# Channel pair products split into 64-row half blocks, with the layer-0 covariance layout and its symmetric fill-in reworked to match

A Trainium2 kernel in Tile, reviewed for correctness before it was run.

## The reference

~~~python
import numpy as np
import jax
import jax.numpy as jnp
def _softmax(x, axis=-1):
    return jax.nn.softmax(x, axis=axis)
def _gelu(x):
    return jax.nn.gelu(x, approximate=True)
def _silu(x):
    return jax.nn.silu(x)
def _sigmoid(x):
    return jax.nn.sigmoid(x)
def _layernorm(x, axis=-1, eps=1e-5):
    m = jnp.mean(x, axis=axis, keepdims=True)
    v = jnp.var(x, axis=axis, keepdims=True)
    return (x - m) / jnp.sqrt(v + eps)
def _scatter_add(tgt, idx, src, axis=0):
    return tgt.at[idx].add(src)
def _segment_sum(src, seg, n):
    return jax.ops.segment_sum(src, seg, n)
kernel_name = 'mk_conv_preact_d2_conv_nchw256_c8e142'
def setup_inputs(seed: int = 0):
    np.random.seed(seed)
    _w = jnp.asarray
    def _rec_inputs():
        import jax
        import jax.numpy as jnp
        _gk = jax.random.key(seed)
        x = -0.0003482 + 1 * jax.random.normal(jax.random.fold_in(_gk, 1), (8, 256, 96, 96), jnp.float32)
        return x
    x = _rec_inputs()
    def _L0_conv_setup():
        import jax, jax.numpy as jnp
        import numpy as np
        NUM_HEADS = 8
        EPS = 1e-12
        def pconv(x, w, b=None):
            y = jnp.einsum('bchw,oc->bohw', x, w)
            if b is not None:
                y = y + b[None, :, None, None]
            return y
        def l2_normalize_lastdim(z):
            n = jnp.sqrt(jnp.sum(jnp.real(z * jnp.conj(z)), axis=-1, keepdims=True))
            return z / jnp.maximum(n, EPS)
        key = jax.random.key(seed)
        ks = jax.random.split(key, 9)
        b, c, h, w = (8, 256, 96, 96)
        scale = 0.02
        x = jax.random.normal(ks[0], (b, c, h, w), dtype=jnp.float32)
        w1 = jax.random.normal(ks[1], (c, c), dtype=jnp.float32) * scale
        b1 = jax.random.normal(ks[2], (c,), dtype=jnp.float32) * scale
        w2 = jax.random.normal(ks[3], (c, c), dtype=jnp.float32) * scale
        b2 = jax.random.normal(ks[4], (c,), dtype=jnp.float32) * scale
        w3 = jax.random.normal(ks[5], (c, c), dtype=jnp.float32) * scale
        b3 = jax.random.normal(ks[6], (c,), dtype=jnp.float32) * scale
        w_out = jax.random.normal(ks[7], (c, c), dtype=jnp.float32) * scale
        temperature = jnp.ones((NUM_HEADS, 1, 1), dtype=jnp.float32)
        return {'x': x, 'w1': w1, 'b1': b1, 'w2': w2, 'b2': b2, 'w3': w3, 'b3': b3, 'w_out': w_out, 'temperature': temperature}
    _L0_conv_all = _L0_conv_setup()
    _L0_conv_in = {k: v for k, v in _L0_conv_all.items() if k in ('w1', 'b1', 'w2', 'b2', 'w3', 'b3', 'w_out', 'temperature', )}
    del _L0_conv_all
    def _L1_conv_setup():
        import jax, jax.numpy as jnp
        import numpy as np
        EPS = 1e-06
        key = jax.random.key(seed)
        ks = jax.random.split(key, 7)
        B, C, H, W = (8, 256, 128, 128)
        ratio = 8
        d = C // ratio
        x = jax.random.normal(ks[0], (B, C, H, W), dtype=jnp.float32)
        Wq = jax.random.normal(ks[1], (d, C), dtype=jnp.float32) * 0.05
        bq = jax.random.normal(ks[2], (d,), dtype=jnp.float32) * 0.05
        Wk = jax.random.normal(ks[3], (d, C), dtype=jnp.float32) * 0.05
        bk = jax.random.normal(ks[4], (d,), dtype=jnp.float32) * 0.05
        Wv = jax.random.normal(ks[5], (C, C), dtype=jnp.float32) * 0.05
        bv = jax.random.normal(ks[6], (C,), dtype=jnp.float32) * 0.05
        return {'x': x, 'Wq': Wq, 'bq': bq, 'Wk': Wk, 'bk': bk, 'Wv': Wv, 'bv': bv}
    _L1_conv_all = _L1_conv_setup()
    _L1_conv_in = {k: v for k, v in _L1_conv_all.items() if k in ('Wq', 'bq', 'Wk', 'bk', 'Wv', 'bv', )}
    del _L1_conv_all
    return {
        "x": x,
        "L0_conv_w1": _L0_conv_in["w1"],
        "L0_conv_b1": _L0_conv_in["b1"],
        "L0_conv_w2": _L0_conv_in["w2"],
        "L0_conv_b2": _L0_conv_in["b2"],
        "L0_conv_w3": _L0_conv_in["w3"],
        "L0_conv_b3": _L0_conv_in["b3"],
        "L0_conv_w_out": _L0_conv_in["w_out"],
        "L0_conv_temperature": _L0_conv_in["temperature"],
        "L1_conv_Wq": _L1_conv_in["Wq"],
        "L1_conv_bq": _L1_conv_in["bq"],
        "L1_conv_Wk": _L1_conv_in["Wk"],
        "L1_conv_bk": _L1_conv_in["bk"],
        "L1_conv_Wv": _L1_conv_in["Wv"],
        "L1_conv_bv": _L1_conv_in["bv"],
    }
def reference(x, L0_conv_w1, L0_conv_b1, L0_conv_w2, L0_conv_b2, L0_conv_w3, L0_conv_b3, L0_conv_w_out, L0_conv_temperature, L1_conv_Wq, L1_conv_bq, L1_conv_Wk, L1_conv_bk, L1_conv_Wv, L1_conv_bv):
    import jax
    import jax.numpy as jnp
    def _L0_conv_ref(x, w1, b1, w2, b2, w3, b3, w_out, temperature):
        import jax, jax.numpy as jnp
        import numpy as np
        NUM_HEADS = 8
        EPS = 1e-12
        def pconv(x, w, b=None):
            y = jnp.einsum('bchw,oc->bohw', x, w)
            if b is not None:
                y = y + b[None, :, None, None]
            return y
        def l2_normalize_lastdim(z):
            n = jnp.sqrt(jnp.sum(jnp.real(z * jnp.conj(z)), axis=-1, keepdims=True))
            return z / jnp.maximum(n, EPS)
        b, c, h, w = x.shape
        head = NUM_HEADS
        cp = c // head
        hw = h * w
        q_f = jnp.fft.fft2(pconv(x, w1, b1), axes=(-2, -1))
        k_f = jnp.fft.fft2(pconv(x, w2, b2), axes=(-2, -1))
        v_f = jnp.fft.fft2(pconv(x, w3, b3), axes=(-2, -1))
        q_f = q_f.reshape(b, head, cp, hw)
        k_f = k_f.reshape(b, head, cp, hw)
        v_f = v_f.reshape(b, head, cp, hw)
        q_f = l2_normalize_lastdim(q_f)
        k_f = l2_normalize_lastdim(k_f)
        attn = jnp.einsum('bhcn,bhdn->bhcd', q_f, k_f) * temperature[None].astype(q_f.dtype)
        attn = jax.lax.complex(jax.nn.softmax(jnp.real(attn), axis=-1), jax.nn.softmax(jnp.imag(attn), axis=-1))
        out = jnp.einsum('bhcd,bhdn->bhcn', attn, v_f)
        out = jnp.abs(jnp.fft.ifft2(out, axes=(-2, -1)))
        out = out.reshape(b, c, h, w)
        return pconv(out, w_out)
    def _L1_conv_ref(x, Wq, bq, Wk, bk, Wv, bv):
        import jax, jax.numpy as jnp
        import numpy as np
        EPS = 1e-06
        B, C, H, W = x.shape
        N = H * W
        xf = x.reshape(B, C, N)
        q = jax.nn.softplus(jnp.einsum('dc,bcn->bnd', Wq, xf) + bq)
        k = jax.nn.softplus(jnp.einsum('dc,bcn->bdn', Wk, xf) + bk[None, :, None])
        v = jnp.einsum('ec,bcn->ben', Wv, xf) + bv[None, :, None]
        attn_map = jnp.einsum('bdn,ben->bde', k, v)
        k_sum = jnp.sum(k, axis=-1) + EPS
        norm = 1.0 / jnp.einsum('bnd,bd->bn', q, k_sum)
        out = jnp.einsum('bnd,bde,bn->ben', q, attn_map, norm)
        return out.reshape(B, C, H, W)
    def _gn(v, G=32, eps=1e-5):
        B_, C_, H_, W_ = v.shape
        g = v.reshape(B_, G, C_ // G, H_, W_)
        m = jnp.mean(g, axis=(2, 3, 4), keepdims=True)
        s = jnp.var(g, axis=(2, 3, 4), keepdims=True)
        return ((g - m) / jnp.sqrt(s + eps)).reshape(v.shape)
    def _ln_c(v, eps=1e-6):
        m = jnp.mean(v, axis=1, keepdims=True)
        s = jnp.var(v, axis=1, keepdims=True)
        return (v - m) / jnp.sqrt(s + eps)
    def _ln_t(v, eps=1e-5):
        m = jnp.mean(v, axis=-1, keepdims=True)
        s = jnp.var(v, axis=-1, keepdims=True)
        return (v - m) / jnp.sqrt(s + eps)
    def _to_tokens(v):
        B_, C_, H_, W_ = v.shape
        return v.reshape(B_, C_, H_ * W_).transpose(0, 2, 1)
    def _from_tokens(t, like):
        B_, C_, H_, W_ = like.shape
        return t.transpose(0, 2, 1).reshape(B_, C_, H_, W_)
    x = x + _L0_conv_ref(_gn(x), L0_conv_w1, L0_conv_b1, L0_conv_w2, L0_conv_b2, L0_conv_w3, L0_conv_b3, L0_conv_w_out, L0_conv_temperature)
    x = x + _L1_conv_ref(_gn(x), L1_conv_Wq, L1_conv_bq, L1_conv_Wk, L1_conv_bk, L1_conv_Wv, L1_conv_bv)
    return x
~~~

## The kernel before

This version passed the check below.

Parts that the change does not touch are left out, as marked.

~~~python
from contextlib import ExitStack
from math import pi, sin
import concourse.bass as bass
import concourse.tile as tile
from concourse import mybir
from concourse.masks import make_identity
from concourse._compat import with_exitstack
F32 = mybir.dt.float32
AF = mybir.ActivationFunctionType
ALU = mybir.AluOpType
AX = mybir.AxisListType
P = 128
KC = 2
HEAD = 32
D = 32
ROWS = 8
TR = 4
G = 4
NB8 = 8
NZ = 33
NH = 8
GN_EPS = 1e-5
NORM_EPS = 1e-12
KSUM_EPS = 1e-6
@with_exitstack
def two_layer_kernel(ctx: ExitStack, tc: tile.TileContext, x, w1t, b1, w2t, b2, w3, b3, wot, temp,
                     wqt, bq, wkt, bk, wvt, bv, gavg, gmat, tmat, out):
    nc = tc.nc
    B, C, H, W = x.shape
    HW = H * W
    NT = H // ROWS
    TW = ROWS * W
    CH = 384
    PR = CH // W
    NC = HW // CH
    NB = 4
    NS = NC // NB
    HB = W // 2
    AW = HW + 16
    LO = AW - 2 * NS * CH
    NG = H // 2 // G
    NQ = W // 32
    assert C == KC * P and H == W and TW == 2 * CH and NT == 2 * NS and NC == 2 * NT and W <= P and NG % 2 == 0 and TR == G
    assert C == 32 * NB8 and W == 32 * NQ and PR * W == CH and HB % PR == 0 and NG * 2 * G == H
    const = ctx.enter_context(tc.tile_pool(name="const", bufs=1))
    one = ctx.enter_context(tc.tile_pool(name="one", bufs=1))
    two = ctx.enter_context(tc.tile_pool(name="two", bufs=2))
    four = ctx.enter_context(tc.tile_pool(name="four", bufs=4))
    ring = ctx.enter_context(tc.tile_pool(name="ring", bufs=5))
    psum = ctx.enter_context(tc.tile_pool(name="psum", bufs=5, space=bass.MemoryType.PSUM))
    dram = ctx.enter_context(tc.tile_pool(name="dram", bufs=1, space=bass.MemoryType.DRAM))
    pacc = ctx.enter_context(tc.tile_pool(name="pacc", bufs=3, space=bass.MemoryType.PSUM))
    x_v = x.rearrange("b (k p) h w -> b p k (h w)", p=P)
    out_v = out.rearrange("b (k p) h w -> b p k (h w)", p=P)
    arenas = [const.tile([P, KC, AW], F32, name=f"arena{i}") for i in range(2)]
    def x_of(b):
        return arenas[b % 2]
    def y_of(b):
        return arenas[1 - b % 2]
    def acc_tile(name):
        return pacc.tile([P, 512], F32, tag="acc", name=name)
    def ring_tile(name):
        return ring.tile([P, 2 * NQ * (C + 2)], F32, tag="ring", name=name)
    def ps_tile(name):
        return psum.tile([P, 512], F32, tag="ps", name=name)
    def load_x(b, t):
        nc.sync.dma_start(out=x_of(b)[:, :, t * TW:(t + 1) * TW], in_=x_v[b, :, :, t * TW:(t + 1) * TW])
    SG = NB8 * 2 * W
    TO = 2 * SG + 4
    def staged(b, v, at=0):
        return x_of(b)[:, v % 2, at * SG:at * SG + SG + at]
    def turned(b):
        return [x_of(b)[:, c, TO:TO + 2 * NQ * C].rearrange("p (q r n) -> p q r n", q=NQ, r=2) for c in range(2)]
    def load_grouped(b, v):
        xs = x[b].rearrange("(c i) h w -> i c h w", i=32)
        if 2 * v == NG:
            m = H // 2
            f, g = (staged(b, v, i)[:, 0:C].rearrange("p (c w) -> p c w", c=NB8) for i in range(2))
            for q in range(NQ):
                s = slice(32 * q, 32 * q + 32)
                n = 32 if q else 31
                o = W + 1 - 32 * (q + 1)
                nc.sync.dma_start(out=f[s], in_=xs[:, :, m, s])
                nc.sync.dma_start(out=g[s, :, 0:n], in_=xs[:, :, m, o:o + n])
            return
        f, g = (staged(b, v, i)[:, 0:SG].rearrange("p (c w) -> p c w", c=NB8) for i in range(2))
        for a in range(G):
            h, s = 2 * (G * v + a), slice(32 * a, 32 * a + 32)
            nc.sync.dma_start(out=f[s], in_=xs[:, :, h:h + 2].rearrange("p c r w -> p c (r w)"))
            if h:
# ... lines 91 to 96 left out
    ident = const.tile([P, P], F32, name="ident")
    make_identity(nc, ident)
    ones = const.tile([P, P], F32, name="ones")
    nc.vector.memset(ones, 1.0)
    mask4 = const.tile([P, D + 4], F32, name="mask4")
    nc.vector.memset(mask4, 0.0)
    gsel = const.tile([P, NZ, 4], F32, name="gsel")
    nc.vector.memset(gsel, 0.0)
    esel = const.tile([P, 4], F32, name="esel")
    nc.vector.memset(esel, 0.0)
    for j in range(4):
        s = slice(32 * j, 32 * j + 32)
        nc.vector.memset(mask4[s, 4 + j:5 + j], 1.0)
        nc.vector.memset(mask4[s, 12 + j:D + 4:4], 1.0)
        nc.vector.memset(esel[s, j:j + 1], 1.0 / HEAD)
    rep4 = const.tile([P, P], F32, name="rep4")
    sel8 = const.tile([P, 8 * D], F32, name="sel8")
    NX = 4
    WI = 15
    xT = const.tile([P, NX, 2, C + 2], F32, name="xT")
    gavg_sb = const.tile([P, P], F32, name="gavg_sb")
    gri = setup[:, 6 * W:6 * W + 2 * P]
    pw = const.tile([P, 1], F32, name="pw")
    nc.vector.memset(pw, 1.0)
    nc.vector.memset(pw[0:32], 0.5 ** 0.5)
    hw2 = const.tile([P, 1], F32, name="hw2")
    nc.vector.memset(hw2, -2.0 * HW)
    for m in range(KC):
        nc.vector.memset(hw2[32 * m:32 * m + 1], 2.0 * HW)
    epsb = const.tile([P, 1], F32, name="epsb")
    nc.vector.memset(epsb, GN_EPS)
    wo = const.tile([P, KC, C], F32, name="wo")
    wo_v = wot.rearrange("(n q) o -> q n o", q=HEAD)
    wkq0 = const.tile([P, KC, 2, D], F32, name="wkq0")
    b12 = const.tile([P, 2, P], F32, name="b12")
    b3col = const.tile([P, KC], F32, name="b3col")
    bkq4 = const.tile([P, 2], F32, name="bkq4")
    tcol = const.tile([P, KC], F32, name="tcol")
    def load_small():
        nc.gpsimd.memset(b12[0:64], 0.0)
        yield
        for c, v in enumerate((b1, b2)):
            for m in range(KC):
                nc.sync.dma_start(out=b12[32 * m:32 * m + 1, c, :], in_=v[m * P:(m + 1) * P].unsqueeze(0))
        yield
        for c, v in enumerate((bk, bq)):
            nc.sync.dma_start(out=bkq4[:, c:c + 1], in_=bass.AP(v.tensor, v.offset, [[0, 4], [1, 32], [1, 1]]))
        for k in range(KC):
            nc.sync.dma_start(out=tcol[:, k:k + 1], in_=bass.AP(temp.tensor, temp.offset + 4 * k, [[1, 4], [0, HEAD], [1, 1]]))
        yield
        for c, v in enumerate((wkt, wqt)):
            nc.sync.dma_start(out=wkq0[:, :, c, :], in_=v.rearrange("(k p) o -> p k o", p=P))
        nc.sync.dma_start(out=b3col, in_=b3.rearrange("(k p) -> p k", p=P))
        yield
        nc.sync.dma_start(out=wo[:, 0, :], in_=bass.AP(wot.tensor, wot.offset, [[C, 16], [HEAD * C, NH], [1, C]]))
        for j in range(16):
            nc.sync.dma_start(out=wo[NH * j:NH * j + NH, 1, :], in_=wo_v[HEAD - j if j else 16])
            if j % 4 == 3:
                yield
    csn = const.tile([P, 3, H], F32, name="csn")
    N = H // 2
# ... lines 158 to 163 left out
    rt = dram.tile([H, 2 * W], F32, name="rt")
    NP = NG
    RW = TR * (W + 2) + P - W
    rx = dram.tile([NP + 1, W, RW], F32, name="rx")
    xtd = dram.tile([2, NG // 2, P, 2 * NQ * C], F32, name="xtd")
    xtm = dram.tile([W, C], F32, name="xtm")
    def tables():
        pcs = ps_tile("pcs")
        for c in range(2):
            nc.tensor.matmul(pcs[0:H, c:c + 1], lhsT=csn[0:1, c, :], rhs=ones[0:1, 0:1], start=True, stop=True)
# ... lines 174 to 186 left out
        v = rt[0:N + 1, 1:]
        nc.sync.dma_start(out=rows[:, :, 1:W + 1], in_=bass.AP(v.tensor, v.offset, [[1, W], [2 * W, N + 1], [1, W]]))
        nc.scalar.copy(rows[:, :, 0:1], csn[0:W, 2, 0:N + 1].unsqueeze(2))
        nc.scalar.mul(rows[:, :, W + 1:W + 2], csn[0:W, 2, 0:N + 1].unsqueeze(2), -1.0)
        nc.scalar.copy(big[:, (N + 1) * (W + 2):], csn[0:W, 2, 0:P - W])
        yield
        for q in range(NQ):
            s = slice(32 * q, 32 * q + 32)
            v = big[s, 0:NP * TR * (W + 2)]
            src = bass.AP(v.tensor, v.offset, [list(v.ap[0]), [TR * (W + 2), NP], [1, RW]])
            nc.sync.dma_start(out=rx[0:NP].rearrange("i (j q) w -> q j i w", q=NQ)[q], in_=src)
        nc.sync.dma_start(out=rx[NP][:, 0:P + 2], in_=big[:, N * (W + 2):N * (W + 2) + P + 2])
# ... lines 199 to 201 left out
        for j in range(4):
# ... lines 203 to 205 left out
            nc.vector.tensor_copy(gsel[:, 32, j:j + 1], gri[:, o + 16:o + 17])
        nc.vector.reduce_sum(rep4[:, 0:D], ident.rearrange("p (j d) -> p d j", d=D), axis=AX.X)
        for j in range(1, 4):
            nc.vector.tensor_copy(rep4[:, 32 * j:32 * j + 32], rep4[:, 0:D])
        nc.vector.tensor_copy(sel8.rearrange("p (i d) -> p i d", d=D), rep4[:, 0:8].unsqueeze(2).to_broadcast([P, 8, D]))
        nc.vector.tensor_scalar_mul(csn[:, 0:2, N + 1:H], csn[:, 0:2, N + 1:H], -1.0)
        yield from load_small()
    def tm_tile(name):
        return four.tile([P, 2 * (C + 2)], F32, tag="tm", name=name)[0:W, 0:RW]
    def stats_chunk(st, b, c, k):
        nc.vector.bn_stats(out=st[:, k, c, :], in_=x_of(b)[:, k, c * CH:(c + 1) * CH])
    def new_stats(name):
        return one.tile([P, KC, NC, 6], F32, tag="st", name=name)
    def aggregate(mv, st, k):
        nc.vector.bn_aggr(out=mv[:, k, :], in_=st[:, k, :, :].rearrange("p n s -> p (n s)"))
    def group_norm(mv, name, first=2):
        yield first
        pm = ps_tile(f"gm_{name}")
        nc.tensor.matmul(pm[:, 0:KC], lhsT=gavg_sb, rhs=mv[:, :, 0], start=True, stop=True)
        pv = ps_tile(f"gv_{name}")
        nc.tensor.matmul(pv[:, 0:KC], lhsT=gavg_sb, rhs=mv[:, :, 1], start=True, stop=False)
        dm = two.tile([P, KC], F32, tag="dm", name=f"dm_{name}")
        nc.vector.tensor_sub(dm, mv[:, :, 0], pm[:, 0:KC])
        dv = two.tile([P, KC], F32, tag="dv", name=f"dv_{name}")
        nc.scalar.activation(dv, dm, AF.Square)
        nmean = two.tile([P, KC], F32, tag="nmean", name=f"nmean_{name}")
        nc.vector.tensor_scalar_mul(nmean, pm[:, 0:KC], -1.0)
        yield 1
        nc.tensor.matmul(pv[:, 0:KC], lhsT=gavg_sb, rhs=dv, start=False, stop=True)
        sd = two.tile([P, KC], F32, tag="sd", name=f"sd_{name}")
        nc.scalar.activation(sd, pv[:, 0:KC], AF.Sqrt, bias=epsb)
        rstd = two.tile([P, KC], F32, tag="rstd", name=f"rstd_{name}")
        nc.vector.reciprocal(rstd, sd)
        return nmean, rstd, dm
    s0 = {}
    R2 = 0.5 ** 0.5
# ... lines 242 to 255 left out
    def first_loads():
        nc.sync.dma_start(out=t0[:, 0:2 * W], in_=tmat[0, :, W:3 * W])
        x0 = x_of(0)
        def load(lo, hi):
            nc.sync.dma_start(out=x0[:, :, lo * W:hi * W], in_=x_v[0, :, :, lo * W:hi * W])
        for lo, hi in ((0, 4), (H - 4, H), (4, 8), (H - 8, H - 4), (8, 16), (H - 16, H - 8)):
            load(lo, hi)
        yield
        load(16, 24)
        yield
        for lo in (H - 24, 24, H - 32):
            load(lo, lo + 8)
        yield
        for t in range(4, NT // 2):
# ... lines 270 to 272 left out
    def first_sums():
        b = 0
        x0 = x_of(0)
        acc = [acc_tile(f"acc{c}_{b}") for c in range(2)]
        CB = C + 2
        NU = H // 4
        eos, gs = {}, {}
        xr = x0[:, :, 0:HW].rearrange("p k (h w) -> p k h w", w=W)
        def mirrored(u):
            nr = 2 if u < NU else 1
            g = two.tile([P, CH], F32, tag="v16", name=f"g_{b}_{u}")[:, 0:KC * nr * W].rearrange("p (k r w) -> p k r w", k=KC, r=nr)
            h = H - 2 * u
            parts = [(g, xr[:, :, h:h - nr:-1])] if u else [(g[:, :, r:r + 1], xr[:, :, (H - r) % H:(H - r) % H + 1]) for r in range(nr)]
            for to, v in parts:
                nc.scalar.copy(to[:, :, :, 1:W], v[:, :, :, W - 1:0:-1])
                nc.scalar.copy(to[:, :, :, 0:1], v[:, :, :, 0:1])
            return g
        def turn(u):
# ... lines 291 to 295 left out
            for c in range(2):
                pt = ps_tile(f"x_{b}_{u}_{c}")
                for r in range(nr):
                    for k in range(KC):
                        v = g[:, k, r, :] if c else xr[:, k, 2 * u + r, :]
                        nc.tensor.transpose(pt[0:W, r * C + k * P:r * C + (k + 1) * P], v, ident)
                copy = nc.vector.tensor_copy if c else nc.scalar.copy
                copy(t[:, c * N2:c * N2 + nr * C], pt[0:W, 0:nr * C])
        def pair(u):
            nr = 2 if u < NU else 1
            eo = ring_tile(f"eo_{b}_{u}")[0:W, 0:2 * nr * CB].rearrange("p (q c n) -> p q c n", q=nr, c=2)
            f, g = (place(u)[:, c * N2:c * N2 + nr * C].rearrange("p (r n) -> p r n", r=nr) for c in range(2))
            e, o = (eo[:, :, c, 1:C + 1] for c in range(2))
            nc.gpsimd.memset(eo[:, :, :, 0:CB:CB - 1], 1.0 if u < NU else R2)
            if u in (0, NU):
                nc.gpsimd.memset(eo[:, 0, :, 0:CB:CB - 1], R2)
                nc.vector.tensor_scalar_mul(o[:, 0], g[:, 0], R2)
                nc.vector.scalar_tensor_tensor(e[:, 0], in0=f[:, 0], scalar=R2, in1=o[:, 0], op0=ALU.mult, op1=ALU.add)
                nc.vector.scalar_tensor_tensor(o[:, 0], in0=f[:, 0], scalar=R2, in1=o[:, 0], op0=ALU.mult, op1=ALU.subtract)
                e, o, f, g = (v[:, 1:] for v in (e, o, f, g))
            if u < NU:
                nc.gpsimd.tensor_add(e, f, g)
                nc.vector.tensor_sub(o, f, g)
            eos[u] = eo
        gs[0] = mirrored(0)
        turn(0)
        turn(1)
        pair(0)
        yield
        for u in range(NU + 1):
            if u + 2 <= NU:
                turn(u + 2)
            if u < NU:
                pair(u + 1)
            eo = eos.pop(u)
            for q in range(2 if u < NU else 1):
                products(acc, eo, q, W, u == 0 and q == 0, u == NU)
            yield
        s0[b] = acc, weights(b)
    def weights(b):
        wl = ring_tile(f"wl_{b}")[:, 0:6 * C].rearrange("p (k o) -> p k o", k=KC)
        for o, v in enumerate((w1t, w2t, w3)):
            nc.sync.dma_start(out=wl[:, :, o * C:(o + 1) * C], in_=v.rearrange("(k p) o -> p k o", p=P))
        return wl
    def products(acc, eo, q, np_, first, last):
        for c in range(2):
            for m in range(KC):
                nc.tensor.matmul(acc[c][:, m * (C + 1):m * (C + 1) + C + 1 - m * P],
                                 lhsT=eo[0:np_, q, c, 1 + m * P:1 + (m + 1) * P],
                                 rhs=eo[0:np_, q, c, m * (P + 1):C + 1 + m], start=(first and m == 0), stop=last,
                                 skip_group_check=True)
    def pair_sums(b):
        ready = {}
        def prepare(key, step):
            if key in (("turn", 10), ("pair", 10), ("turn", 11), ("turn", 12)):
                held[key] = step()
            else:
                finish(step())
        def make(u):
            ready[u] = pair(u)
            yield
        acc = [acc_tile(f"acc{c}_{b}") for c in range(2)]
        CB = C + 2
        wrap = two.tile([P, 2 * NB8], F32, tag="wrap", name=f"wrap_{b}")
        def turn_blocks(u):
            v, r = divmod(u, 2)
            t = turned(b)
            if u == NG:
                f, g = (staged(b, v, i)[0:W, 0:C].rearrange("p (c w) -> p c w", c=NB8) for i in range(2))
                nc.vector.tensor_copy(g[0:32, :, 31:32], f[0:32, :, 0:1])
                for i, src in enumerate((f, g[:, :, ::-1])):
                    nc.vector.transpose(out=t[i][0:W, 0, 0].rearrange("p (c i) -> p c i", c=NB8), in_=src)
                nc.sync.dma_start(out=xtm, in_=t[0][0:W, 0, 0])
                return
# ... lines 370 to 375 left out
            g = x_of(b)[:, v % 2, o:o + SG].rearrange("p (c n) -> p c n", c=NB8)[:, :, W - 1::-1]
            for i, src in enumerate((f[:, :, r], g)):
                nc.vector.transpose(out=t[i][:, :, r].rearrange("p q (c i) -> p q c i", c=NB8),
                                    in_=src.rearrange("p c (q w) -> p q c w", q=NQ))
# ... lines 380 to 385 left out
        def pair(u):
            eo = ring_tile(f"eo_{b}_{u}").rearrange("p (q c n) -> p q c n", q=NQ, c=2)
            nq, np_ = (NQ, P) if u < NG else (1, W)
            ft, gt = (t[0:np_, 0:nq, u % 2] for t in turned(b))
            e, o = (eo[0:np_, 0:nq, c, 1:C + 1] for c in range(2))
            (nc.gpsimd if u < NG else nc.vector).memset(eo[0:np_, 0:nq, :, 0:CB:CB - 1], 1.0 if u < NG else R2)
            if u == 0:
                nc.gpsimd.memset(eo[0:32, 0:nq, :, 0:CB:CB - 1], R2)
            if u in (0, NG):
                w = R2 if u else pw
# ... lines 396 to 401 left out
            else:
                nc.gpsimd.tensor_add(e, ft, gt)
                (nc.gpsimd if b and u % 2 else nc.vector).tensor_sub(o, ft, gt)
            return eo, nq, np_
        finish(turn_blocks(0))
        finish(make(0))
        finish(turn_blocks(1))
        if b:
            finish(make(1))
        yield
        for u in range(NG + 1):
            eo, nq, np_ = ready.pop(u)
            for q in range(nq):
                if q == 0 and u < NG and u + 1 not in ready:
                    prepare(("pair", u + 1), lambda u=u: make(u + 1))
                if q == 1 and u + 2 <= NG:
                    prepare(("turn", u + 2), lambda u=u: turn_blocks(u + 2))
                if (u, q) == (NG - 1, 1):
                    wl = weights(b)
                products(acc, eo, q, np_, u == 0 and q == 0, u == NG)
                yield
        s0[b] = acc, wl
    y0 = {}
    m0 = {}
    def attention(b):
        acc, wl = s0.pop(b)
        w12, w3n = wl[:, :, 0:2 * C], wl[:, :, 2 * C:3 * C]
        scr = [ring_tile(f"scr{i}_{b}") for i in range(3)]
        CW = 3 * P
        odd = scr[2][:, 4 * C:4 * C + CW]
        nc.scalar.copy(odd, acc[1][:, 1:CW + 1])
        mv = two.tile([P, KC, 2], F32, tag="mv", name=f"mv_a{b}")
        nc.vector.tensor_scalar_mul(mv[:, :, 0], acc[0][:, 0:CW + 2:CW + 1], 1.0 / HW)
        cov = scr[2][:, 0:4 * C].rearrange("p (c n) -> p c n", c=2)
        nc.vector.tensor_add(cov[:, 0, 0:CW], acc[0][:, 1:CW + 1], odd)
        yield 2
        dg = scr[1][:, 6 * P:8 * P].rearrange("p (k n) -> p k n", k=KC)
        nc.vector.tensor_mul(dg, cov[:, 0, 0:4 * P].rearrange("p (k n) -> p k n", k=KC)[:, :, 0:P],
                             ident.unsqueeze(1).to_broadcast([P, KC, P]))
        ss = two.tile([P, KC, 2], F32, tag="ss", name=f"ss_{b}")
        nc.vector.reduce_sum(ss[:, :, 0], dg, axis=AX.X)
        yield 1
        nc.vector.tensor_sub(cov[:, 1, 0:CW], acc[0][:, 1:CW + 1], odd)
        at = scr[1][:, 6 * P:6 * P + KC * (NZ + 3) * NH].rearrange("p (m n h) -> p m n h", m=KC, h=NH)
        nc.gpsimd.memset(at, 0.0)
        nc.vector.tensor_mul(ss[:, :, 1], mv[:, :, 0], mv[:, :, 0])
        nc.vector.scalar_tensor_tensor(mv[:, :, 1], in0=ss[:, :, 0], scalar=0.5 / HW, in1=ss[:, :, 1],
                                       op0=ALU.mult, op1=ALU.subtract)
        nc.vector.tensor_scalar_max(mv[:, :, 1], mv[:, :, 1], 0.0)
        nmean, rstd, dm = yield from group_norm(mv, f"a{b}", 3)
        dmm = two.tile([P, KC, 2], F32, tag="dmm", name=f"dmm_{b}")
        for c, v in enumerate((dm, mv[:, :, 0])):
            nc.vector.tensor_mul(dmm[:, :, c], v, rstd)
        yield 4
        pb = ps_tile(f"qkm_{b}")
        for k in range(KC):
            for m in range(KC):
                nc.tensor.matmul(pb[32 * m:32 * m + 2, 0:2 * P], lhsT=dmm[:, k, :],
                                 rhs=w12[:, k, :].rearrange("p (c n) -> p c n", c=2)[:, :, m * P:(m + 1) * P],
                                 start=(k == 0), stop=(k == KC - 1), skip_group_check=True)
        yield 1
        qkm = [scr[1][32 * m:32 * m + 2, 0:6 * P].rearrange("p (i c n) -> p i c n", i=3, c=2) for m in range(KC)]
        for m in range(KC):
            nc.vector.tensor_add(qkm[m][:, 0], b12[32 * m:32 * m + 2],
                                 pb[32 * m:32 * m + 2, 0:2 * P].rearrange("p (c n) -> p c n", c=2))
        yield 1
        for m in range(KC):
            nc.scalar.activation(qkm[m][:, 1], qkm[m][:, 0], AF.Copy, scale=hw2[32 * m:32 * m + 2])
            nc.vector.scalar_tensor_tensor(qkm[m][:, 2], in0=qkm[m][:, 0], scalar=hw2[32 * m:32 * m + 2], in1=qkm[m][:, 0],
                                           op0=ALU.mult, op1=ALU.mult)
        yield 1
        pt = ps_tile(f"covT_{b}")
        nc.tensor.transpose(pt[:, 0:P], cov[:, 1, P:2 * P], ident)
        nc.scalar.activation(cov[:, 1, CW:CW + P], pt[:, 0:P], AF.Copy, scale=rstd[:, 1:2])
        nc.vector.tensor_scalar_mul(cov[:, 0, 0:P], cov[:, 0, 0:P], rstd[:, 0:1])
        nc.vector.tensor_scalar(cov[:, 0, P:2 * P], cov[:, 0, P:2 * P], scalar1=rstd[:, 0:1], scalar2=2.0,
                                op0=ALU.mult, op1=ALU.mult)
        nc.vector.tensor_scalar_mul(cov[:, 0, 2 * P:CW], cov[:, 0, 2 * P:CW], rstd[:, 1:2])
        def block(c, k, m):
            i = (0, 1, 3, 2)[2 * k + m] * P
            return cov[:, c, i:i + P]
        yield 3
        prod = scr[0][:, 0:4 * C].rearrange("p (k n) -> p k n", k=KC)
        for m in range(KC):
            pv = ps_tile(f"cw_{b}_{m}")
            for k in range(m + 1):
                nc.tensor.matmul(pv, lhsT=block(0, k, m), rhs=w12[:, k, :], start=(k == 0), stop=(k == m))
            nc.vector.scalar_tensor_tensor(prod[:, m, :], in0=pv, scalar=rstd[:, m:m + 1], in1=w12[:, m, :],
                                           op0=ALU.mult, op1=ALU.mult)
            r = slice(32 * m, 32 * m + 2)
            part = prod[r, 0, :].rearrange("p (c n) -> p c n", c=2)[:, :, m * P:(m + 1) * P]
            nc.vector.tensor_add(part, part, qkm[m][:, 2])
            v = cov[:, 1, 0:C] if m == 0 else cov[:, 1, C:CW]
            nc.scalar.activation(v, v, AF.Copy, scale=rstd[:, m:m + 1])
            yield 1
        pu = ps_tile(f"cw2_{b}")
        for m in range(KC):
            for k in range(KC):
                nc.tensor.matmul(pu[:, m * C:(m + 1) * C], lhsT=block(1, k, m), rhs=w12[:, k, C:2 * C],
                                 start=(k == 0), stop=(k == KC - 1))
        cw2 = scr[2][:, 4 * C:6 * C].rearrange("p (k n) -> p k n", k=KC)
        for m in range(KC):
            nc.scalar.activation(cw2[:, m, :], pu[:, m * C:(m + 1) * C], AF.Copy, scale=rstd[:, m:m + 1])
        yield 2
        lg = [acc_tile(f"lg{m}_{b}")[:, 0:P] for m in range(KC)]
        for m in range(KC):
            r = slice(m * P, (m + 1) * P)
            for k in range(KC):
                nc.tensor.matmul(lg[m], lhsT=w12[:, k, r], rhs=cw2[:, k, r], start=(k == 0), stop=False)
            nc.tensor.matmul(lg[m], lhsT=qkm[m][:, 1, 0], rhs=qkm[m][:, 0, 1], start=False, stop=True)
            yield 1
        pk = ps_tile(f"ssk_{b}")
        for k in range(KC):
            nc.tensor.matmul(pk[:, 0:C], lhsT=ones, rhs=prod[:, k, C:2 * C], start=(k == 0), stop=(k == KC - 1))
        rk = scr[0][:, 4 * C:5 * C]
        nc.scalar.activation(rk, pk[:, 0:C], AF.Sqrt, scale=0.5 * HW)
        nc.vector.tensor_scalar_max(rk, rk, NORM_EPS)
        nc.vector.reciprocal(rk, rk)
        yield 1
        pq = ps_tile(f"ssq_{b}")
        for m in range(KC):
            r = slice(m * P, (m + 1) * P)
            for k in range(KC):
                nc.tensor.matmul(pq[:, m:m + 1], lhsT=prod[:, k, r], rhs=ones[:, 0:1], start=(k == 0), stop=(k == KC - 1))
        rq = one.tile([P, KC], F32, tag="rq", name=f"rq_{b}")
        nc.scalar.activation(rq, pq[:, 0:KC], AF.Sqrt, scale=0.5 * HW)
        nc.vector.tensor_scalar_max(rq, rq, NORM_EPS)
        nc.vector.reciprocal(rq, rq)
        nc.vector.scalar_tensor_tensor(rq, in0=rq, scalar=0.5 * HW, in1=tcol, op0=ALU.mult, op1=ALU.mult)
        yield 3
        ls = two.tile([P, KC, HEAD], F32, tag="l", name=f"l_{b}")
        for m in range(KC):
            for j in range(4):
                s = slice(32 * j, 32 * j + 32)
                nc.vector.tensor_mul(ls[s, m], lg[m][s, s], rk[s, m * P + 32 * j:m * P + 32 * j + 32])
        nc.vector.tensor_mul(ls, ls, rq.unsqueeze(2).to_broadcast([P, KC, HEAD]))
        nmax = two.tile([P, KC], F32, tag="nmax", name=f"nmax_{b}")
        nc.vector.reduce_max(nmax, ls, axis=AX.X, negate=True)
        yield 1
        ssum = two.tile([P, KC], F32, tag="ssum", name=f"ssum_{b}")
# ... lines 542 to 544 left out
        nc.vector.reciprocal(ssum, ssum)
        sbd = scr[0][:, 5 * C:6 * C].rearrange("p (m n) -> p m n", m=KC)
        nc.gpsimd.memset(sbd, 0.0)
        for j in range(4):
            s = slice(32 * j, 32 * j + 32)
            nc.vector.tensor_mul(sbd[s, :, s], ls[s], ssum[s].unsqueeze(2).to_broadcast([HEAD, KC, HEAD]))
        yield 4
        pa = ps_tile(f"at_{b}").rearrange("p (m n) -> p m n", m=KC)
        for m in range(KC):
            nc.tensor.matmul(pa[:, m, 0:4 * NZ], lhsT=sbd[:, m], rhs=gsel.rearrange("p n h -> p (n h)"), start=(m == 0), stop=True,
# ... lines 555 to 559 left out
        MZ = (NZ + 3) * NH
        mz = one.tile([P, KC, MZ], F32, tag="wbig", name=f"mz_{b}")
        nc.gpsimd.memset(mz[:, :, NZ * NH:MZ], 0.0)
        for k in range(KC):
            pm = ps_tile(f"mz_{b}_{k}")
            for m in range(KC):
                nc.tensor.matmul(pm[:, 0:NZ * NH], lhsT=w3n[:, m, k * P:(k + 1) * P],
                                 rhs=at[:, m, 0:NZ].rearrange("p n h -> p (n h)"), start=(m == 0), stop=(m == KC - 1))
            nc.vector.tensor_scalar_mul(mz[:, k, 0:NZ * NH], pm[:, 0:NZ * NH], rstd[:, k:k + 1])
            yield 1
        m0[b] = mz, nmean, at
    def b3_part(b):
        pg = ps_tile(f"b3_{b}")
        mz, nmean, at = m0.pop(b)
        atf = at.rearrange("p m n h -> p m (n h)")
        for c in range(3):
            for j, r in enumerate(blocks(c)):
                for k in range(KC):
                    nc.tensor.matmul(pg[r, c:c + 1], lhsT=columns(atf, k, c, j), rhs=b3col[:, k:k + 1],
                                     start=(c == 0 and k == 0), stop=(k == KC - 1), skip_group_check=True)
        beta = one.tile([P, 3], F32, tag="beta", name=f"beta_{b}")
        nc.vector.tensor_copy(beta, pg[:, 0:3])
        m0[b] = mz, nmean, beta
    def columns(t, k, c, j):
        return t[:, k, c * P:(c + 1) * P] if c < 2 else t[:, k, 2 * P:2 * P + 32]
    def blocks(c):
        return [slice(0, P)] if c < 2 else [slice(32 * j, 32 * j + 32) for j in range(4)]
    y1 = {}
    def rotate(b):
        y = y_of(b)[:, :, 0:HW].rearrange("p k (f h w) -> p k f h w", f=2, w=HB)
        ys = new_stats(f"ys_{b}").rearrange("p k n s -> p k (n s)")
        y1[b] = ys
        def load_r(i):
            tm = tm_tile(f"tm_{b}_{i}")
            o = (TR if i < NP else 1) * (W + 2) + P - W
            v = rx[i][:, 0:o]
            if b == 0 and i < NP:
                v = v.rearrange("(j q) w -> q j w", q=NQ)
            nc.sync.dma_start(out=tm[:, 0:o], in_=v)
# ... lines 599 to 601 left out
        slots = [area[0:W, k, o + 4 * C * i:o + 4 * C * (i + 1)].rearrange("p (c m) -> p c m", c=2)
                 for k, o, n in ((0, LO, 3), (1, LO, 3), (0, LO + 12 * C, 1)) for i in range(n)]
        assert LO + 16 * C <= AW and LO + 12 * C <= LO + NS * CH + 2 * CH
        xts, tms = {}, {}
        at_ = [0]
# ... lines 607 to 623 left out
        def step(i):
            c, h, piece = order[i]
            tm, xt = tms[piece], xts[i // 2][:, c].rearrange("p (r n) -> p r n", r=2)
            rows = [0] if (c, h) in ((1, 0), (0, N)) else [0, 1]
            pu = (acc_tile if b and 3 <= i < 16 else ps_tile)(f"y_{b}_{c}_{h}")
            t = h % TR
            for r in rows:
# ... lines 631 to 638 left out
            v = src[:, :, :, 0:W] if c else src[:, :, :, W:0:-1]
            copy = (nc.scalar.copy, nc.vector.tensor_copy)[i % 2]
            copy(y[:, :, :, g:g + nr, :], v.rearrange("p k r (f w) -> p k f r w", f=2))
            copy(ys[:, :, g:g + nr], src[:, :, :, W if c else 0])
        def steps():
            for i in range(len(order)):
# ... lines 645 to 650 left out
    def images(b):
        mz, nmean, beta = m0.pop(b)
        x, y = x_of(b), y_of(b)
        ys = y1.pop(b)[:, :, 0:H + 1]
        yz = y[:, :, 0:HW].rearrange("p k (f h w) -> p k f h w", f=2, w=HB)
        pg = ps_tile(f"zs_{b}")
        for c in range(3):
            for j, r in enumerate(blocks(c)):
                for k in range(KC):
                    nc.tensor.matmul(pg[r, c * (H + 1):(c + 1) * (H + 1)], lhsT=columns(mz, k, c, j), rhs=ys[:, k, :],
                                          start=(c == 0 and k == 0), stop=(k == KC - 1), skip_group_check=True)
        nc.vector.tensor_add(beta.unsqueeze(2), beta.unsqueeze(2),
                             pg[:, 0:3 * (H + 1)].rearrange("p (c h) -> p c h", c=3)[:, :, H:H + 1])
# ... lines 664 to 668 left out
        tab16 = xT[:, 1, 0, 0:H]
        for i, (c, o, op) in enumerate(((0, 1, ALU.add), (0, 1, ALU.subtract), (1, 0, ALU.subtract), (1, 0, ALU.add))):
            nc.vector.scalar_tensor_tensor(tab[i // 2][:, i % 2, :], in0=csn[:, 0, :], scalar=beta[:, c:c + 1], in1=sg[o],
                                           op0=ALU.mult, op1=op)
        nc.vector.tensor_scalar_mul(tab16, csn[:, 0, :], beta[:, 2:3])
        nc.vector.tensor_mul(sg[2], sg[2], sg[2])
        kxt[b] = [four.tile([P, 2 * (C + 2)], F32, tag="tm", name=f"xt{i}_{b}")[:, 0:2 * (C + 2)].rearrange(
# ... lines 676 to 679 left out
        mv = two.tile([P, KC, 2], F32, tag="mv", name=f"mv_b{b}")
# ... lines 681 to 684 left out
        def project(i, e):
            n = slice(i * CH, (i + 1) * CH)
            for m in range(KC):
                po = (ps_tile if m and b + 1 < B and i >= WI - 1 else acc_tile)(f"po_{b}_{i}_{m}")
                for k in range(KC):
                    nc.tensor.matmul(po[:, 0:CH], lhsT=wo[:, k, m * P:(m + 1) * P], rhs=e[:, k, :],
                                     start=(k == 0), stop=(k == KC - 1))
                nc.vector.tensor_add(x[:, m, n], x[:, m, n], po[:, 0:CH])
                if i == NC - 1:
                    stats_chunk(st1, b, i, m)
                    aggregate(mv, st1, m)
            if i < NC - 1:
                for m in range(KC):
                    stats_chunk(st1, b, i, m)
        pending = []
        for i in range(NC):
            if i % 8 == 0:
                v16 = []
                p16 = [ps_tile(f"z16_{b}_{i + t}") for t in (0, 4)]
                for t in range(2):
                    for k in range(KC):
                        for j, r in enumerate(blocks(2)):
                            apply(p16[t][r], k, 2, j, i + 4 * t + j)
                for t in range(2):
                    v = two.tile([P, CH], F32, tag="v16", name=f"v16_{b}_{i + 4 * t}")
# ... lines 710 to 714 left out
                    v16.append(v)
            if i % 2 == 0 and 3 + i // 2 < NT:
                for t in range(0 if i == 0 else 3 + i // 2, 4 + i // 2):
                    load_x(b, t)
            if b + 1 < B and i in (12, 13):
                load_grouped(b + 1, i - 12)
            e = ring_tile(f"e_{b}_{i}")[:, 0:4 * CH].rearrange("p (t n) -> p t n", t=4)
# ... lines 722 to 743 left out
    def layer1(b):
# ... lines 745 to 749 left out
        wkq = one.tile([P, KC, 2, D], F32, tag="wkq", name=f"wkq_{b}")
        wvs = one.tile([P, KC, C], F32, tag="wbig", name=f"wvs_{b}")
# ... lines 752 to 754 left out
        warm = one.tile([P, 1], F32, tag="warm", name=f"warm_{b}")
# ... lines 756 to 763 left out
        bkqs = one.tile([P, 2], F32, tag="bkqs", name=f"bkqs_{b}")
# ... lines 765 to 773 left out
        def rest(c, s):
            e = ex[:, c, s * CH:(s + 1) * CH]
            u = two.tile([P, CH], F32, tag="v16", name=f"spu_{b}_{c}_{s}")
# ... lines 777 to 872 left out
        ksum = one.tile([P, 1], F32, tag="ksum", name=f"ksum_{b}")
        nc.vector.tensor_copy(ksum, pt[:, C:C + 1])
        kse = one.tile([P, 1], F32, tag="kse", name=f"kse_{b}")
# ... lines 876 to 888 left out
        rec = two.tile([P, CH], F32, tag="v16", name=f"rec_{b}")
# ... lines 890 to 904 left out
    def output(b, x, kq, rec, am, columns_of, fetch=None, sums=None, mixed=None):
# ... lines 906 to 935 left out
        for s in range(NS):
            for m in range(KC):
# ... lines 938 to 943 left out
                for j in range(NB):
# ... lines 945 to 947 left out
                    else:
                        t = two.tile([P, CH], F32, tag="v16", name=f"po_{b}_{s}_{m}_{j}")
# ... lines 950 to 976 left out
    E = mybir.EngineType
# ... lines 978 to 1004 left out
_OUT = ((8, 256, 96, 96), 'float32')
def kernel(x, L0_conv_w1, L0_conv_b1, L0_conv_w2, L0_conv_b2, L0_conv_w3, L0_conv_b3, L0_conv_w_out,
# ... lines 1007 to 1035 left out
    for name, a in ins:
        a = _np.ascontiguousarray(a)
        arrays[f"in_{name}_dram"] = a
        args.append(nc.dram_tensor(f"in_{name}_dram", a.shape, _mybir.dt.from_np(a.dtype),
                                   kind="ExternalInput").ap())
    shape, dtype = _OUT
    args.append(nc.dram_tensor("out_0_dram", shape, _mybir.dt.from_np(_np.dtype(dtype)),
# ... lines 1043 to 1048 left out
~~~

## The change

The Gram matrices of the even and odd parts are symmetric, so `products` now computes only ten of the sixteen 64x64 channel blocks. It uses four 64-row matmuls that share one bank per matrix, and the column sums ride along. `attention` evacuates the packed layout in one sweep and rebuilds the missing mirror blocks with six PE transposes before the covariance is used. The three accumulator slots are zeroed once at the start so that the gaps in the packed layout hold finite numbers.

~~~diff
--- before.py
+++ after.py
@@ -9,8 +9,9 @@
 AF = mybir.ActivationFunctionType
 ALU = mybir.AluOpType
 AX = mybir.AxisListType
 P = 128
+HP = 64
 KC = 2
 HEAD = 32
 D = 32
 ROWS = 8
@@ -60,8 +61,10 @@
     def acc_tile(name):
         return pacc.tile([P, 512], F32, tag="acc", name=name)
     def ring_tile(name):
         return ring.tile([P, 2 * NQ * (C + 2)], F32, tag="ring", name=name)
+    for i in range(3):
+        nc.vector.memset(acc_tile(f"clear{i}"), 0.0)
     def ps_tile(name):
         return psum.tile([P, 512], F32, tag="ps", name=name)
     def load_x(b, t):
         nc.sync.dma_start(out=x_of(b)[:, :, t * TW:(t + 1) * TW], in_=x_v[b, :, :, t * TW:(t + 1) * TW])
@@ -338,12 +341,20 @@
             nc.sync.dma_start(out=wl[:, :, o * C:(o + 1) * C], in_=v.rearrange("(k p) o -> p k o", p=P))
         return wl
     def products(acc, eo, q, np_, first, last):
         for c in range(2):
-            for m in range(KC):
-                nc.tensor.matmul(acc[c][:, m * (C + 1):m * (C + 1) + C + 1 - m * P],
-                                 lhsT=eo[0:np_, q, c, 1 + m * P:1 + (m + 1) * P],
-                                 rhs=eo[0:np_, q, c, m * (P + 1):C + 1 + m], start=(first and m == 0), stop=last,
+            v = eo[0:np_, q, c]
+            for m in range(4):
+                if m == 3:
+                    to, of = C + 2, bass.AP(v.tensor, v.offset, [list(v.ap[0]), [C - HP + 1, 2], [1, HP + 1]])
+                    n = 2 * (HP + 1)
+                else:
+                    to, lo, n = ((0, 0, 3 * HP + 1), (HP + 1, HP + 1, 3 * HP + 1), (C + 3, P + 1, P + 1))[m]
+                    of = v[:, lo:lo + n]
+                o = acc[c][m % 2 * HP:m % 2 * HP + HP, to:to + n]
+                if m == 3:
+                    o = o.rearrange("p (f n) -> p f n", f=2)
+                nc.tensor.matmul(o, lhsT=v[:, 1 + m * HP:1 + (m + 1) * HP], rhs=of, start=(first and m < 2), stop=last,
                                  skip_group_check=True)
     def pair_sums(b):
         ready = {}
         def prepare(key, step):
@@ -426,18 +437,23 @@
     def attention(b):
         acc, wl = s0.pop(b)
         w12, w3n = wl[:, :, 0:2 * C], wl[:, :, 2 * C:3 * C]
         scr = [ring_tile(f"scr{i}_{b}") for i in range(3)]
-        CW = 3 * P
-        odd = scr[2][:, 4 * C:4 * C + CW]
+        KB = C + 2
+        CW = KB + P
+        odd = scr[2][:, 4 * KB:4 * KB + CW]
         nc.scalar.copy(odd, acc[1][:, 1:CW + 1])
         mv = two.tile([P, KC, 2], F32, tag="mv", name=f"mv_a{b}")
-        nc.vector.tensor_scalar_mul(mv[:, :, 0], acc[0][:, 0:CW + 2:CW + 1], 1.0 / HW)
-        cov = scr[2][:, 0:4 * C].rearrange("p (c n) -> p c n", c=2)
+        for i in range(2):
+            h = slice(HP * i, HP * i + HP)
+            o = (C + 1) * i
+            nc.vector.tensor_scalar_mul(mv[h, 0:1, 0], acc[0][h, o:o + 1], 1.0 / HW)
+        nc.vector.tensor_scalar_mul(mv[:, 1:2, 0], acc[0][:, CW + 1:CW + 2], 1.0 / HW)
+        cov = scr[2][:, 0:4 * KB].rearrange("p (c n) -> p c n", c=2)
         nc.vector.tensor_add(cov[:, 0, 0:CW], acc[0][:, 1:CW + 1], odd)
         yield 2
         dg = scr[1][:, 6 * P:8 * P].rearrange("p (k n) -> p k n", k=KC)
-        nc.vector.tensor_mul(dg, cov[:, 0, 0:4 * P].rearrange("p (k n) -> p k n", k=KC)[:, :, 0:P],
+        nc.vector.tensor_mul(dg, cov[:, 0].rearrange("p (k n) -> p k n", k=KC)[:, :, 0:P],
                              ident.unsqueeze(1).to_broadcast([P, KC, P]))
         ss = two.tile([P, KC, 2], F32, tag="ss", name=f"ss_{b}")
         nc.vector.reduce_sum(ss[:, :, 0], dg, axis=AX.X)
         yield 1
@@ -447,9 +463,16 @@
         nc.vector.tensor_mul(ss[:, :, 1], mv[:, :, 0], mv[:, :, 0])
         nc.vector.scalar_tensor_tensor(mv[:, :, 1], in0=ss[:, :, 0], scalar=0.5 / HW, in1=ss[:, :, 1],
                                        op0=ALU.mult, op1=ALU.subtract)
         nc.vector.tensor_scalar_max(mv[:, :, 1], mv[:, :, 1], 0.0)
-        nmean, rstd, dm = yield from group_norm(mv, f"a{b}", 3)
+        yield 1
+        pf = ps_tile(f"cf_{b}")[:, 0:6 * HP].rearrange("p (c i n) -> p c i n", c=2, n=HP)
+        for c in range(2):
+            for i, (h, o) in enumerate(((0, 0), (0, KB), (HP, KB))):
+                nc.tensor.transpose(pf[:, c, i], cov[h:h + HP, c, o:o + P], ident[h:h + HP, h:h + HP])
+        nc.scalar.copy(cov[HP:P].rearrange("p c (k n) -> p c k n", k=KC)[:, :, :, 0:HP], pf[HP:P, :, 0:2])
+        nc.vector.tensor_copy(cov[0:HP, :, 3 * HP:4 * HP], pf[0:HP, :, 2])
+        nmean, rstd, dm = yield from group_norm(mv, f"a{b}", 2)
         dmm = two.tile([P, KC, 2], F32, tag="dmm", name=f"dmm_{b}")
         for c, v in enumerate((dm, mv[:, :, 0])):
             nc.vector.tensor_mul(dmm[:, :, c], v, rstd)
         yield 4
@@ -475,11 +498,11 @@
         nc.scalar.activation(cov[:, 1, CW:CW + P], pt[:, 0:P], AF.Copy, scale=rstd[:, 1:2])
         nc.vector.tensor_scalar_mul(cov[:, 0, 0:P], cov[:, 0, 0:P], rstd[:, 0:1])
         nc.vector.tensor_scalar(cov[:, 0, P:2 * P], cov[:, 0, P:2 * P], scalar1=rstd[:, 0:1], scalar2=2.0,
                                 op0=ALU.mult, op1=ALU.mult)
-        nc.vector.tensor_scalar_mul(cov[:, 0, 2 * P:CW], cov[:, 0, 2 * P:CW], rstd[:, 1:2])
+        nc.vector.tensor_scalar_mul(cov[:, 0, KB:CW], cov[:, 0, KB:CW], rstd[:, 1:2])
         def block(c, k, m):
-            i = (0, 1, 3, 2)[2 * k + m] * P
+            i = (0, P, CW, KB)[2 * k + m]
             return cov[:, c, i:i + P]
         yield 3
         prod = scr[0][:, 0:4 * C].rearrange("p (k n) -> p k n", k=KC)
         for m in range(KC):
@@ -490,17 +513,17 @@
                                            op0=ALU.mult, op1=ALU.mult)
             r = slice(32 * m, 32 * m + 2)
             part = prod[r, 0, :].rearrange("p (c n) -> p c n", c=2)[:, :, m * P:(m + 1) * P]
             nc.vector.tensor_add(part, part, qkm[m][:, 2])
-            v = cov[:, 1, 0:C] if m == 0 else cov[:, 1, C:CW]
+            v = cov[:, 1, 0:C] if m == 0 else cov[:, 1, KB:CW]
             nc.scalar.activation(v, v, AF.Copy, scale=rstd[:, m:m + 1])
             yield 1
         pu = ps_tile(f"cw2_{b}")
         for m in range(KC):
             for k in range(KC):
                 nc.tensor.matmul(pu[:, m * C:(m + 1) * C], lhsT=block(1, k, m), rhs=w12[:, k, C:2 * C],
                                  start=(k == 0), stop=(k == KC - 1))
-        cw2 = scr[2][:, 4 * C:6 * C].rearrange("p (k n) -> p k n", k=KC)
+        cw2 = scr[2][:, 4 * KB:4 * KB + 2 * C].rearrange("p (k n) -> p k n", k=KC)
         for m in range(KC):
             nc.scalar.activation(cw2[:, m, :], pu[:, m * C:(m + 1) * C], AF.Copy, scale=rstd[:, m:m + 1])
         yield 2
         lg = [acc_tile(f"lg{m}_{b}")[:, 0:P] for m in range(KC)]
~~~

## The check

The check is the build for the chip, then a run in the instruction-level simulator with its race detector on. The run must end, and the outputs must be finite and agree with the reference within bounds. The ways it can end:

A. it passes
B. a data race: two accesses to the same memory (SBUF, PSUM or DRAM) that nothing orders, a PSUM bank conflict among them
C. a semaphore race: a wait that different increments can meet, or an increment or clear that is not ordered with a wait and can change what the wait sees
D. deadlock or hang: instructions wait on each other for ever, whether the build finds the cycle, the simulator stops, or the run times out
E. NaN or inf turns up in an output or on the way
F. wrong values: finite, but they differ from the reference by more than the check allows
G. a read of memory that was never written or still holds another tile's data, or an access out of bounds
H. the build refuses the kernel: no space, an operand or instruction that the hardware rules do not allow, or a check of the builder such as low-precision accumulation
I. the chip stops the program with an error

## The review, before the run

**Packed layout in `acc[c]`.** The four matmuls of `products` write these regions:
- m=0: rows 0-63, columns 0-192 (sum, ch 0-191).
- m=1: rows 64-127, columns 65-257 (ch 64-255, sum).
- m=2: rows 0-63, columns 259-387 (ch 128-255, sum).
- m=3: rows 64-127, columns 258-387 (sum, ch 0-63, ch 192-255, sum).

All ten unique blocks are present. No matmul writes rows 0-63 × columns 193-258 or rows 64-127 × columns 0-64.

**Reads of the gaps (least trusted).** With `KB` = 258 and `CW` = 386, `nc.scalar.copy(odd, acc[1][:, 1:CW + 1])` reads columns 1-386 on all 128 partitions. That includes 66 columns on the lower half and 64 on the upper half that this tile never wrote. The `tensor_add` and `tensor_sub` over `acc[0][:, 1:CW + 1]` do the same.

The only cover is `nc.vector.memset(acc_tile(f"clear{i}"), 0.0)`. That writes three other tiles of tag `acc`, whose slots `acc0_0` and `acc1_0` take over later. The bytes are finite, so no NaN appears, and memset, matmul and read are ordered through the slot release. However, the gap bytes still belong to `clear0..2`, and for later images to `po` tiles. The simulator refuses these reads of bytes that belong to an earlier tile.

The values would be harmless. `dg` multiplies the upper-half gap by zeros of `ident`, and the fill-in copies overwrite the gaps that are used later. The read itself is still a stale-tile read, and it first occurs in `attention(0)`. The old code read columns 0-385, all of them written.

**Written-bits.** `start=(first and m < 2)` puts one start on quadrants 0-1 and one on quadrants 2-3. The Trainium skill's PSUM page says a start clears the bits of its bank only in the quadrants it writes. The m=1 start therefore leaves m=0 intact, and m=2 and m=3 overwrite on clear bits. `pb` already interleaves two starts in different quadrants of one bank. Safe.

**Operands.** The m=3 rhs AP has step 193, count 2 and run 65, so it covers columns 0-64 and 193-257 of 258, in bounds. Its output is [64, 2, 65]. Building an AP from a tile slice has a precedent in the `rx` store. Output start partitions 0 and 64 with M=64 are legal column tiles.

**Means.** Sum columns 0, 257 and 387 match `o = (C + 1) * i` and `CW + 1`. Safe.

**Fill-in.** `pf` is 384 columns wide and fits one bank. Its three transposes per matrix read only written blocks:
- i=0 gives (1,0), placed at rows 64-127, columns 0-63.
- i=1 gives (3,2), placed at rows 64-127, columns 258-321, after i=2 has read (3,0) there.
- i=2 gives (0,3), placed at rows 0-63, columns 192-255.

Tile orders the write-after-read on `cov`. The later `covT` transpose reads completed blocks. `block` offsets (0, P, CW, KB) agree with where the data lies.

**Row tiles.** The transposes alternate between row tiles 0 and 64 into one bank. The Trainium skill's PSUM page warns of collisions between row tiles on hardware. All are PE instructions in program order, so a simulator report is possible but less likely.

**Space.** `cov` ends at 1032, `odd` at 1418 and `cw2` at 1544, all within the 1548 columns of the ring tile. The transposed block ends at 514 of 516. Safe.

**Slots and schedule.** The `clear` tiles are released after one write each. `pf` is consumed in the same step that fills it. `yield 1` plus `first=2` keeps the former delay of three. No cycle is visible, and Tile generates all semaphores.

**Numerics.** The arithmetic stays fp32, and both Gram matrices are symmetric, so mirroring is valid.

Chances: A 26%, B 5%, C 1%, D 2%, E 4%, F 3%, G 55%, H 3%, I 1%.

Forecast: G

## The result

The version read memory that it had not written, or went out of bounds.

~~~text
RuntimeError: Attempt to read data for psum tensor acc1_0_228 (id: 6) accessed memory that's potentially conflicting with
  - clear1_82 (line 62, id: 2)
~~~

## The repair

A later version passed the same check. Against the failing version:

~~~diff
--- before.py
+++ after.py
@@ -56,20 +56,18 @@
     arenas = [const.tile([P, KC, AW], F32, name=f"arena{i}") for i in range(2)]
     def x_of(b):
         return arenas[b % 2]
     def y_of(b):
         return arenas[1 - b % 2]
     def acc_tile(name):
         return pacc.tile([P, 512], F32, tag="acc", name=name)
     def ring_tile(name):
         return ring.tile([P, 2 * NQ * (C + 2)], F32, tag="ring", name=name)
-    for i in range(3):
-        nc.vector.memset(acc_tile(f"clear{i}"), 0.0)
     def ps_tile(name):
         return psum.tile([P, 512], F32, tag="ps", name=name)
     def load_x(b, t):
         nc.sync.dma_start(out=x_of(b)[:, :, t * TW:(t + 1) * TW], in_=x_v[b, :, :, t * TW:(t + 1) * TW])
     SG = NB8 * 2 * W
     TO = 2 * SG + 4
     def staged(b, v, at=0):
         return x_of(b)[:, v % 2, at * SG:at * SG + SG + at]
     def turned(b):
@@ -342,19 +340,20 @@
         return wl
     def products(acc, eo, q, np_, first, last):
         for c in range(2):
             v = eo[0:np_, q, c]
             for m in range(4):
                 if m == 3:
                     to, of = C + 2, bass.AP(v.tensor, v.offset, [list(v.ap[0]), [C - HP + 1, 2], [1, HP + 1]])
                     n = 2 * (HP + 1)
                 else:
-                    to, lo, n = ((0, 0, 3 * HP + 1), (HP + 1, HP + 1, 3 * HP + 1), (C + 3, P + 1, P + 1))[m]
+                    to, n = ((0, 3 * HP + 1), (HP + 1, 3 * HP + 1), (C + 3, P + 1))[m] if not first else ((0, C + 2), (0, C + 2), (C + 2, P + 2))[m]
+                    lo = to - (m // 2) * (P + 2)
                     of = v[:, lo:lo + n]
                 o = acc[c][m % 2 * HP:m % 2 * HP + HP, to:to + n]
                 if m == 3:
                     o = o.rearrange("p (f n) -> p f n", f=2)
                 nc.tensor.matmul(o, lhsT=v[:, 1 + m * HP:1 + (m + 1) * HP], rhs=of, start=(first and m < 2), stop=last,
                                  skip_group_check=True)
     def pair_sums(b):
         ready = {}
         def prepare(key, step):
@@ -459,24 +458,25 @@
         yield 1
         nc.vector.tensor_sub(cov[:, 1, 0:CW], acc[0][:, 1:CW + 1], odd)
         at = scr[1][:, 6 * P:6 * P + KC * (NZ + 3) * NH].rearrange("p (m n h) -> p m n h", m=KC, h=NH)
         nc.gpsimd.memset(at, 0.0)
         nc.vector.tensor_mul(ss[:, :, 1], mv[:, :, 0], mv[:, :, 0])
         nc.vector.scalar_tensor_tensor(mv[:, :, 1], in0=ss[:, :, 0], scalar=0.5 / HW, in1=ss[:, :, 1],
                                        op0=ALU.mult, op1=ALU.subtract)
         nc.vector.tensor_scalar_max(mv[:, :, 1], mv[:, :, 1], 0.0)
         yield 1
-        pf = ps_tile(f"cf_{b}")[:, 0:6 * HP].rearrange("p (c i n) -> p c i n", c=2, n=HP)
+        pf = ps_tile(f"cf_{b}")[:, 0:4 * HP].rearrange("p (c i n) -> p c i n", c=2, n=HP)
+        pg = ps_tile(f"cg_{b}")[:, 0:2 * HP].rearrange("p (c n) -> p c n", n=HP)
         for c in range(2):
-            for i, (h, o) in enumerate(((0, 0), (0, KB), (HP, KB))):
-                nc.tensor.transpose(pf[:, c, i], cov[h:h + HP, c, o:o + P], ident[h:h + HP, h:h + HP])
-        nc.scalar.copy(cov[HP:P].rearrange("p c (k n) -> p c k n", k=KC)[:, :, :, 0:HP], pf[HP:P, :, 0:2])
-        nc.vector.tensor_copy(cov[0:HP, :, 3 * HP:4 * HP], pf[0:HP, :, 2])
+            for to, h, o in ((pf[:, c, 0], 0, 0), (pf[:, c, 1], 0, KB), (pg[:, c], HP, KB)):
+                nc.tensor.transpose(to, cov[h:h + HP, c, o:o + P], ident[h:h + HP, h:h + HP])
+        nc.scalar.copy(cov[HP:P].rearrange("p c (k n) -> p c k n", k=KC)[:, :, :, 0:HP], pf[HP:P])
+        nc.vector.tensor_copy(cov[0:HP, :, 3 * HP:4 * HP], pg[0:HP])
         nmean, rstd, dm = yield from group_norm(mv, f"a{b}", 2)
         dmm = two.tile([P, KC, 2], F32, tag="dmm", name=f"dmm_{b}")
         for c, v in enumerate((dm, mv[:, :, 0])):
             nc.vector.tensor_mul(dmm[:, :, c], v, rstd)
         yield 4
         pb = ps_tile(f"qkm_{b}")
         for k in range(KC):
             for m in range(KC):
                 nc.tensor.matmul(pb[32 * m:32 * m + 2, 0:2 * P], lhsT=dmm[:, k, :],
~~~

## Which parts matter

Each of these was run through the same check:

- only the part of the repair at lines 65 to 66 (from `for i in range(3):`) of the failing version: read memory that it had not written, or went out of bounds ("RuntimeError: Attempt to read data for psum tensor acc1_0_222 (id: 3) accessed memory that's partially uninitialized")
- only the part of the repair at lines 351 to 351 (from `to, lo, n = ((0, 0, 3 * HP + 1), (HP + 1, HP + 1, 3 * HP + 1), (C + 3,`) of the failing version: failed with a data race ("PsumBankConflict: PSUM bank conflict (core 0): PE WRITE(cf_0_1285) and the earlier PE WRITE(cf_0_1285) both use PSUM bank 3, partitions 0-31, and nothing orders them: the earlier instruction is PE instruction #650 and engine PE is only synchronized with PE instructions through #632. PSUM collision: two Tensor Engine matmuls from different row tiles (stationary operands at SBUF partitions 0 and 64, tiling mode 64x128) write the same PSUM bank quadrant (partitions 0-127 and 0-127) without ordering. The PE array runs different row tiles of one tiling mode c")
- only the part of the repair at lines 468 to 473 (from `pf = ps_tile(f"cf_{b}")[:, 0:6 * HP].rearrange("p (c i n) -> p c i n",`) of the failing version: read memory that it had not written, or went out of bounds, as before
- the repair without its part at lines 65 to 66 (from `for i in range(3):`) of the failing version: passed the check
- the repair without its part at lines 351 to 351 (from `to, lo, n = ((0, 0, 3 * HP + 1), (HP + 1, HP + 1, 3 * HP + 1), (C + 3,`) of the failing version: read memory that it had not written, or went out of bounds ("RuntimeError: Attempt to read data for psum tensor acc1_0_222 (id: 3) accessed memory that's partially uninitialized")
- the repair without its part at lines 468 to 473 (from `pf = ps_tile(f"cf_{b}")[:, 0:6 * HP].rearrange("p (c i n) -> p c i n",`) of the failing version: failed with a data race ("PsumBankConflict: PSUM bank conflict (core 0): PE WRITE(cf_0_1279) and the earlier PE WRITE(cf_0_1279) both use PSUM bank 3, partitions 0-31, and nothing orders them: the earlier instruction is PE instruction #650 and engine PE is only synchronized with PE instructions through #632. PSUM collision: two Tensor Engine matmuls from different row tiles (stationary operands at SBUF partitions 0 and 64, tiling mode 64x128) write the same PSUM bank quadrant (partitions 0-127 and 0-127) without ordering. The PE array runs different row tiles of one tiling mode c")

## Why

**The fault.** The new `products` writes only the blocks it needs, but `attention` evacuates the bank as one full rectangle. In the failing version the four matmuls leave two areas within columns 0-387 of each accumulator unwritten. These are rows 0-63 at columns 193-258 and rows 64-127 at columns 0-64.

With `KB = C + 2` = 258 and `CW = KB + P` = 386, the first read of `acc[1]` is `nc.scalar.copy(odd, acc[1][:, 1:CW + 1])`. It covers columns 1-386 on all 128 partitions. So it takes in 66 unwritten columns on the lower half and 64 on the upper half.

**How the message comes about.** The failing version tries to cover those areas with `nc.vector.memset(acc_tile(f"clear{i}"), 0.0)`. That loop writes three tiles of tag `acc`, and the pool has three slots. `acc0_0` and `acc1_0` are the next tiles of that tag and take over the slots of `clear0` and `clear1`.

The zeros are in the bank, but the gap bytes still belong to the earlier tile. The simulator therefore refuses the read and names both: `psum tensor acc1_0_228` against `clear1_82`. Zeroing a tile does not initialise a later tile in the same slot.

**What removes it.** The cure is the replaced line 351 with the `lo` line after it. On the first trip it widens m=0 and m=1 to columns 0-257, and m=2 to columns 258-387. `lo = to - (m // 2) * (P + 2)` gives 0, 0 and 128, so the rhs stays aligned with the output columns.

Every byte in columns 1-386 is now written by the tile's own matmuls. The widened m=0 and m=1 carry the start flag, and m=2 writes after the clear made by m=0. Later trips return to the narrow ranges.

The gaps then hold partial sums from the first product only. Those finite values never reach a result: zeros of `ident` mask them in `dg`, the fill-in copies overwrite them, or `block` never addresses them.

This is a real initialisation, not a way round the check. The repair without this part fails with "partially uninitialized".

**What does not matter.** The `clear` loop is irrelevant to passing: the repair without its removal passes. Removing it alone only changes the message to "partially uninitialized", because nothing has then written the gap.

**A second fault behind the first.** With only line 351 repaired, the run fails with `PsumBankConflict` on `cf_0`. The six transposes take `cov[h:h + HP, c, o:o + P]` with `h` equal to 0 or `HP`, so they use row tiles 0 and 64. All six write the single bank of `pf`, on partitions 0-127.

The part at lines 468 to 473 moves the row-tile-64 transposes into their own tile `pg`, which is another bank. Without that part the conflict returns. With that part alone the run still stops at the unwritten read. So both parts are needed, and the unwritten read comes first.

**Not settled.** The first message gives no byte range, so the gap columns come from arithmetic on the code. The outputs that the failing version would give if both checks were ignored are not run.

## On a chip

The stale read by itself should do no harm: by the code, the gap bytes are finite and are masked, overwritten or never addressed, so here mainly the checker objects (not run on a chip). The second fault is different: the Trainium skill's PSUM page reports that writes from different row tiles into one bank and quadrant raised the collision error on trn2 at four or more fp32 columns, and these transposes write 64.

## The review in hindsight

The forecast was right. The deciding step was to list the four output rectangles of `products`, subtract them from the range `1:CW + 1`, and then see that the `clear` tiles share slots with the accumulators but are other tiles. The review also named the first read, the copy into `odd` in `attention(0)`, and the message about `acc1_0` and `clear1` agrees with it.

There is one real flaw. On the transposes into `pf` the review wrote: "All are PE instructions in program order, so a simulator report is possible but less likely." It leaned on program order on one engine to order the writes of two row tiles. The PSUM page it cited says that different row tiles may not access one bank at the same time and that software must order them.

The loop showed the hazard before any run: `h` takes both 0 and `HP`, every output lies in the one-bank tile `pf`, and the code puts no wait between them. The part run with only line 351 repaired fails exactly there. The 5% given to B was low for a fault that stood second in line.

## What to carry to other kernels

When a matmul output is narrowed to the blocks that are needed, compare the written rectangles with every later read of that PSUM tile, half by half. A memset through another tile of the same tag does not count as a write of the new tile; one cure is to let the tile's own first matmuls cover the whole range that will be read, after checking that the extra values reach no result. When matmul or transpose operands start at different partitions, such as 0 and 64, in one tiling mode and the outputs share a PSUM bank quadrant, give each row tile its own PSUM bank or order the writes, because issue order on the tensor engine did not satisfy the race detector. One fault can hide the next, so keep reading past the first one found.
